# A change to a kernel

A Trainium2 kernel in raw Bass for eight cores. Each change is traced through the code before it is run; then its result is given, and at the end why.

## The inputs

The reference program's inputs, by name, type and shape, before any split over the cores:

~~~text
L0_attn_x: float32 [4, 1024, 128]
L0_attn_ln_w: float32 [128]
L0_attn_ln_b: float32 [128]
L0_attn_W_in: float32 [128, 512]
L0_attn_conv_w: float32 [256, 1, 4]
L0_attn_conv_b: float32 [256]
L0_attn_W_xproj: float32 [256, 136]
L0_attn_W_dt: float32 [8, 256]
L0_attn_b_dt: float32 [256]
L0_attn_A_log: float32 [256, 64]
L0_attn_D: float32 [256]
L0_attn_W_out: float32 [256, 128]
L0_ffn_wqkv: float32 [2, 128, 1536]
L0_ffn_q_scale: float32 [2, 64]
L0_ffn_k_scale: float32 [2, 64]
L0_ffn_wo: float32 [2, 512, 128]
L0_ffn_ln_g: float32 [2, 128]
L0_ffn_ln_b: float32 [2, 128]
L0_ffn_w1: float32 [2, 128, 682]
L0_ffn_b1: float32 [2, 682]
L0_ffn_w2: float32 [2, 341, 128]
L0_ffn_b2: float32 [2, 128]
L0_c: float32 [4, 128]
L0_wmod: float32 [128, 768]
~~~

## The kernel

This version passes the check below. Parts that the changes do not touch are left out, as marked.

~~~python
from contextlib import ExitStack
import numpy as np
import concourse.bass as bass
from concourse import mybir
F32 = mybir.dt.float32
BF16 = mybir.dt.bfloat16
ALU = mybir.AluOpType
ACT = mybir.ActivationFunctionType
AX = mybir.AxisListType.X
P = 128
BATCHES = 4
CORES = 8
PARTS = CORES // BATCHES
L = 1024
BANK = 512
# ... lines 16 to 28 left out
PAIRS = HEADS // 2
# ... lines 30 to 48 left out
BLOCKS = 2 * PAIRS
SQUARES = 2 * PAIRS
STEPS = NC2 * BLOCKS
# ... lines 52 to 79 left out
class Steps:
# ... lines 81 to 86 left out
    def wait(self, k=None):
        self.eng.wait_ge(self.sem, self.k if k is None else k)
# ... lines 89 to 98 left out
LATE_INV_AT = {1: range(0, 4)}
# ... lines 100 to 106 left out
def adaln_block(nc, x, vecs, W_in, conv_w, W_xproj, W_dt, A_log, W_out, wqkv, wo, w1, w2, wmod,
# ... lines 108 to 110 left out
    with ExitStack() as ctx:
# ... lines 112 to 115 left out
        ps = ctx.enter_context(nc.psum_tensor("ps", [P, 8, BANK], F32))
# ... lines 117 to 119 left out
        ident16 = sb("ident16", [P, P], BF16)
# ... lines 121 to 145 left out
        mask = sb("mask", [P, 2, BANK], BF16)
# ... lines 147 to 187 left out
        warm_tile = bc[:, 0:BANK // 2].bitcast(BF16)
# ... lines 189 to 233 left out
        names = """consts_in centre_in x0_in x1_in vecs_in warm_up mod_in mamba_in attn_in silu_c mod_ps mod_sb consts_ok prep_ok a_ok
            ln_dev ln_sq ln_var_ps ln_eps ln_rstd ln_bc ln_kept hres_ok gate_ok xn_ok xi_ps conv_ok xc_ps z_ps u_ok zs_ok
            wxt_ps wxt_ok wstep_ps wstep_ok bc_ps bc_ok b_out c_out dt_ps sp_abs sp_y sp_t sp_relu sp_ok du_ok up_free up_acc
            ct_ps ct_ok dbu_ok dbp_ok tail_ok da_ok h_ok hc_ok y_acc ht_ps ht_ok yt_acc y_up gated gated_t back_ps gated_up
            mix_ps x1_ok batch_ok
            ident16_ok qbd_ok w0_in w1_in w0_ok w1_ok hs_ok v_ps v_ok v_moved qk_ps sq_ok ss_ps halves_ok raw_ok
            norm_log norm_exp norm_min inv_ps qcol_ps q_ok k_ok
            sim_ps max_ok exp_ok sum_ok rsum_ok prob_ok pt_ps pt_ok o_ps o_ok wo_ps attn_ok fs_ok
            f_dev f_sq f_kept f_var f_eps f_rstd f_bc f_norm f_in rest_sum rest_ok ag_ps g_ok ff_ok w2_ps f_out
            end_ok stored
            vec_step act_step pool_step marks""".split()
        s = {n: sem(n) for n in names}
        b_in = [sem(f"b_in{k}") for k in range(ROWS_B)]
        c_in = [sem(f"c_in{k}") for k in range(C_PIECES)]
        mod_loads = [(wmod_s, wmod), (ident[:], k_ident)]
        x_in = [s["x0_in"], s["x1_in"]]
        mamba_loads = [(w_in, W_in),
                       (convw, conv_w[0:P].rearrange("d o k -> o (d k)").broadcast_to([P, P * TAPS])),
                       (conv_cols, conv_w[P:DI].rearrange("d o k -> d (o k)")),
                       (A, A_log.rearrange("(m p) n -> p m n", p=P)),
                       (w_x, W_xproj.rearrange("(m p) n -> p m n", p=P)),
                       (w_dt[0:RANK], W_dt),
                       (w_out, W_out.rearrange("(m p) n -> p m n", p=P))]
        def layer_loads(l):
            full = (FB - 1) * P
            return [(w_qkv[l], wqkv[l]), (tables[l], k_tables),
                    (w_o[l], wo[l].rearrange("(a p) n -> p a n", p=P)), (w_1[l], w1[l]),
                    (w_2[l][:, 0:FB - 1, :], w2[l, 0:full].rearrange("(a p) n -> p a n", p=P)),
                    (w_2[l][0:FROWS[-1], FB - 1, :], w2[l, full:HID])]
        N_LOADS = len(layer_loads(0))
        weights_in, weights_ok = [s["w0_in"], s["w1_in"]], [s["w0_ok"], s["w1_ok"]]
        def head_halves(w):
            return w[:, 0:2 * INNER].rearrange("p (h a d) -> p h a d", a=2, d=DH // 2)
        def table(act, name):
            act.sem_inc(s["marks"], 1)
            act.preload_act_table_set(name)
        block = ctx.enter_context(nc.Block())
        @block.sync
        def _(sp):
            for ch in range(NC2):
                sp.dma_start(xT[:, ch * BANK:(ch + 1) * BANK], x[:, ch * BANK:(ch + 1) * BANK]).then_inc(x_in[ch], 16)
            for dst, src in mod_loads:
                sp.dma_start(dst, src).then_inc(s["mod_in"], 16)
            for dst, src in mamba_loads:
                sp.dma_start(dst, src).then_inc(s["mamba_in"], 16)
            for dst, src in layer_loads(0):
                sp.dma_start(dst, src).then_inc(weights_in[0], 16)
            sp.dma_start(heads[:], k_heads).then_inc(s["consts_in"], 16)
            sp.dma_start(unhead[:], k_spread).then_inc(s["consts_in"], 16)
            def b_load(G):
                sp.dma_start(B_row[G % ROWS_B], b_rows[G:G + 1].broadcast_to([P, L])).then_inc(b_in[G % ROWS_B], 16)
            sp.wait_ge(s["bc_ok"], NC2)
            sp.dma_start(b_rows, bc[0:NS]).then_inc(s["b_out"], 16)
            sp.dma_start(c_rows, bc[NS:2 * NS, WARM:T0]).then_inc(s["c_out"], 16)
            sp.wait_ge(s["b_out"], 16)
            def c_load(k):
                states = slice(k * C_PIECE, (k + 1) * C_PIECE)
                sp.dma_start(C_up[:, states, :], c_rows[states].unsqueeze(0).broadcast_to([P, C_PIECE, UPRIGHT]))\
                    .then_inc(c_in[k], 16)
            for G in range(2):
                b_load(G)
            sp.wait_ge(s["c_out"], 16)
            c_load(0)
            for G in range(2, ROWS_B):
                b_load(G)
            for G in range(ROWS_B, NS):
                sp.wait_ge(s["dbu_ok"], G - ROWS_B + 1)
                sp.wait_ge(s["dbp_ok"], HALVES * (G - ROWS_B + 1))
                b_load(G)
                if G % C_PIECE == ROWS_B and G // C_PIECE + 1 < C_PIECES:
                    c_load(G // C_PIECE + 1)
            sp.wait_ge(s["batch_ok"], NC2)
            for dst, src in layer_loads(1):
                sp.dma_start(dst, src).then_inc(weights_in[1], 16)
            for l in range(LAYERS):
                sp.wait_ge(s["v_ok"], ATILES * (l + 1) + 2)
                sp.dma_start(vtok[0:WIN, 1:NWIN:2, :], vtok[WIN:P, 0:NWIN - 1:2, :]).then_inc(s["v_moved"], 16)
                sp.dma_start(vtok[WIN:P, 1:NWIN:2, :], vtok[0:WIN, 2:NWIN:2, :]).then_inc(s["v_moved"], 16)
            for ch, (c0, c1) in enumerate(FCOLS):
                sp.wait_ge(s["end_ok"], ch + 1)
                sp.dma_start(out[:, c0 - WIN:c1 - WIN], xT[:, A0 + c0:A0 + c1]).then_inc(s["stored"], 16)
# ... lines 315 to 320 stand in the diff
                return mm
            def on_all_rows(bank, ch, width):
                for t in range(len(blocks_of(width))):
                    n = min(P, width - t * P)
                    mm = pe.matmul(ps[:, bank, t * P:t * P + n], rstd[:, ch, t:t + 1].broadcast_to([P, P]),
                                   ident[:, P - n:], start=True, stop=True)
                return mm
            def deviations(src, waits):
                for ch in range(NC2):
                    pe.wait_ge(*waits[ch])
                    x_ch = src(ch)
                    pe.matmul(ps[:, 4 + ch, 0:x_ch.shape[1]], centre[:], x_ch, start=True, stop=True)\
                        .then_inc(s["ln_dev"], 1)
            def ln_variances(q):
                for ch in range(NC2):
                    pe.wait_ge(s["ln_sq"], NC2 * q + ch + 1)
                    variances(6 + ch, lnB, ch * BANK, LN_WIDTHS[q]).then_inc(s["ln_var_ps"], 1)
            def ln_roots(q):
                for ch in range(NC2):
                    pe.wait_ge(s["ln_rstd"], NC2 * q + ch + 1)
                    on_all_rows(6 + ch, ch, LN_WIDTHS[q]).then_inc(s["ln_bc"], 1)
            def chunk(ap, ch, width=BANK, first=0):
                return ap[:, first + ch * width:first + (ch + 1) * width]
            for name in ("pt_ps", "o_ps"):
                pe.sem_inc(s[name], 2)
            pe.wait_ge(s["warm_up"], 1)
            for k in range(WARM_UPS):
                pe.matmul(ps[:, 7, :], warm_tile[:, 0:P], warm_tile, start=True, stop=True)
            pe.wait_ge(s["centre_in"], 16)
            deviations(lambda ch: chunk(xT, ch), [(x_in[ch], 16) for ch in range(NC2)])
            ln_variances(0)
            pe.wait_ge(s["silu_c"], 1)
            pe.wait_ge(s["mod_in"], 16 * len(mod_loads))
            for j in range(6):
                mm = pe.matmul(ps[:, 0, j:j + 1], wmod_s[:, j * D:(j + 1) * D], silu_c[:], start=True, stop=True)
            mm.then_inc(s["mod_ps"], 1)
            ln_roots(0)
            deviations(lambda ch: chunk(hres, ch), [(s["hres_ok"], ch + 1) for ch in range(NC2)])
            ln_variances(1)
            ln_roots(1)
            pe.wait_ge(s["mamba_in"], 16 * len(mamba_loads))
            for m in range(HALVES):
                mm = pe.transpose(ps[0:RANK, 0, m * P:(m + 1) * P], w_x[:, m, 0:RANK], ident[:])
            mm.then_inc(s["wxt_ps"], 1)
            def step_weights():
                pe.wait_ge(s["wxt_ok"], 1)
                for m in range(HALVES):
                    mm = pe.matmul(ps[:, 1, m * DI:(m + 1) * DI], w_xT[:, m * P:(m + 1) * P], w_dt[0:RANK, :],
                                   start=True, stop=True, skip_group_check=True)
                mm.then_inc(s["wstep_ps"], 1)
            pe.wait_ge(s["prep_ok"], 1)
            for ch in range(NC2):
                pe.wait_ge(s["xn_ok"], ch + 1)
                pe.matmul(ps[:, 2 + ch, :], w_in[:, P:DI], chunk(xn, ch, first=TAPS - 1), start=True, stop=True)\
                    .then_inc(s["xi_ps"], 1)
                if ch == 0:
                    step_weights()
            pe.wait_ge(s["wstep_ok"], 1)
            for ch in range(NC2):
                for k in range(TAPS):
                    mm = pe.matmul(ps[:, ch, :], w_taps[:, k, :], chunk(xn, ch, first=k),
                                   start=(k == 0), stop=(k == TAPS - 1))
                mm.then_inc(s["xc_ps"], 1)
            pe.wait_ge(s["conv_ok"], 1)
            def raw_steps(m, ch):
                for k in (1, 0):
                    mm = pe.matmul(ps[:, 2 - 2 * m + ch, :], w_step[:, k, m * P:(m + 1) * P], chunk(u[:, k, :], ch),
                                   start=(k == 1), stop=(k == 0), skip_group_check=True)
                return mm
            pe.wait_ge(s["u_ok"], 2)
            raw_steps(0, 0).then_inc(s["dt_ps"], 1)
            pe.wait_ge(s["u_ok"], 3)
            raw_steps(0, 1).then_inc(s["dt_ps"], 1)
            raw_steps(1, 0)
            raw_steps(1, 1).then_inc(s["dt_ps"], 1)
            def bc_rows(ch):
                for m in range(HALVES):
                    mm = pe.matmul(ps[:, 4 + ch, :], w_x[:, m, RANK:], chunk(u[:, m, :], ch),
                                   start=(m == 0), stop=(m == HALVES - 1))
                mm.then_inc(s["bc_ps"], 1)
            pe.wait_ge(s["ln_kept"], NC2 * 2)
            for ch in range(NC2):
                bc_rows(ch)
            pe.wait_ge(s["ln_bc"], NC2 * 2)
            pe.wait_ge(s["xn_ok"], NC2)
            for b in range(T_BLOCKS):
                block_of = slice(TAPS - 1 + T0 + b * P, TAPS - 1 + T0 + (b + 1) * P)
                mm = pe.matmul(ps[:, 6 + b // 2, b % 2 * DI:(b % 2 + 1) * DI], xn[:, block_of], w_in[:, DI:],
                               start=(b % 2 == 0), stop=True, skip_group_check=True)
            mm.then_inc(s["z_ps"], 1)
            pe.wait_ge(s["bc_ok"], NC2)
            for m in range(HALVES):
                mm = pe.matmul(ps[:, 4, m * UPRIGHT:(m + 1) * UPRIGHT], w_in[:, DI + m * P:DI + (m + 1) * P],
                               xn[:, TAPS - 1 + WARM:TAPS - 1 + T0], start=(m == 0), stop=True, skip_group_check=True)
            mm.then_inc(s["z_ps"], 1)
            for b in range(T_BLOCKS):
                for m in range(HALVES):
                    mm = pe.matmul(ps[:, 5, b * NS:(b + 1) * NS], u[:, m, T0 + b * P:T0 + (b + 1) * P],
                                   w_x[:, m, RANK + NS:], start=(b == 0 and m == 0), stop=(m == HALVES - 1),
                                   skip_group_check=True)
            mm.then_inc(s["ct_ps"], 1)
            pe.wait_ge(s["up_free"], 1)
            for m in range(HALVES):
                mm = pe.matmul(ps[:, UP_BANK, m * UPRIGHT:(m + 1) * UPRIGHT], diagD[:, m, :], u[:, m, WARM:T0],
                               start=(m == 0), stop=False, skip_group_check=True)
            mm.then_inc(s["up_acc"], 1)
            pe.wait_ge(s["up_free"], HALVES)
            for b in range(T_BLOCKS):
                for m in range(HALVES):
                    mm = pe.matmul(ps[:, b // 2, b % 2 * DI + m * P:b % 2 * DI + (m + 1) * P],
                                   u[:, m, T0 + b * P:T0 + (b + 1) * P], diagD[:, m, :],
                                   start=(b % 2 == 0 and m == 0), stop=False, skip_group_check=True)
            mm.then_inc(s["y_acc"], 1)
            def turn_pair(G, k):
                bank = ps[:, HT_BANK if G < NS - 1 or k == 0 else 6, :]
                pe.wait_ge(s["h_ok"], HALVES * (G + 1))
                if G or k:
                    if G < NS - 1 or k == 0:
                        pe.wait_ge(s["ht_ok"], T_PAIRS * G + k)
                for b in range(2):
                    for m in range(HALVES):
                        tokens = slice(UPRIGHT + (2 * k + b) * P, UPRIGHT + (2 * k + b + 1) * P)
                        mm = pe.transpose(bank[:, b * DI + m * P:b * DI + (m + 1) * P], hst[G % STATES][:, m, tokens],
                                          ident[:])
                mm.then_inc(s["ht_ps"], 1)
            def sum_pair(G, k):
                pe.wait_ge(s["ht_ok"], T_PAIRS * G + k + 1)
                pe.matmul(ps[:, k, :], ident[:], turned_C[(T_PAIRS * G + k) % TURNS], start=False, stop=False,
                          skip_group_check=True).then_inc(s["yt_acc"], 1)
            def sum_upright(G):
                pe.wait_ge(s["hc_ok"], G + 1)
                pe.wait_ge(s["dbu_ok"], min(G + 5, NS))
                pe.matmul(ps[:, UP_BANK, 0:HALVES * UPRIGHT], ident[:], up_C[G % 2].rearrange("p a n -> p (a n)"),
                          start=False, stop=False, skip_group_check=True).then_inc(s["y_up"], 1)
            for G in range(NS):
                turn_pair(G, 0)
                if G:
                    sum_pair(G - 1, 1)
                    sum_upright(G - 1)
                turn_pair(G, 1)
                sum_pair(G, 0)
            sum_upright(NS - 1)
            sum_pair(NS - 1, 1)
            pe.wait_ge(s["h_ok"], HALVES * NS)
            for k in range(T_PAIRS):
                pe.wait_ge(s["gated_t"], k + 1)
                for b in range(2):
                    for m in range(HALVES):
                        mm = pe.transpose(ps[:, 7 - 4 * k, m * DI + b * P:m * DI + (b + 1) * P],
                                          gated_t[:, 2 * k + b, m * P:(m + 1) * P], ident[:])
                mm.then_inc(s["back_ps"], 1)
            for ch in range(NC2):
                pe.wait_ge(s["gated"], ch + 1)
                if ch == 0:
                    pe.wait_ge(s["gated_up"], 1)
                for m in range(HALVES):
                    mm = pe.matmul(ps[:, 4 + ch, 0:LW], w_out[:, m, :], chunk(zs[:, m, :], ch, LW),
                                   start=(m == 0), stop=(m == HALVES - 1))
# ... lines 479 to 485 stand in the diff
                col = (j // PAIRS) * INNER + (j % PAIRS) * P
                if j == 0:
                    pe.wait_ge(s["hs_ok"], NC2 * l + ch + 1)
                if j == 1 and l:
                    pe.wait_ge(s["f_out"], NC2 * (l - 1) + ch + 2)
                pe.wait_ge(s["halves_ok"], STEPS * l + st + 1)
                bank = 2 * (st % 2)
                pe.matmul(ps[:, bank, 0:c1 - c0], w_qkv[l][:, col:col + P], hs[:, c0:c1], start=True, stop=True)
                pe.matmul(ps[:, bank + 1, 0:c1 - c0], w_rot[l][:, col:col + P], hs[:, c0:c1],
                          start=True, stop=True).then_inc(s["qk_ps"], 1)
            def values(l, t):
                n = ATILES * l + t
                pe.wait_ge(s["v_ok"], n + 1)
                pe.matmul(ps[:, 6 + n % 2, :], hs[:, t * P:(t + 1) * P], w_qkv[l][:, 2 * INNER:],
                          start=True, stop=True).then_inc(s["v_ps"], 1)
            def norms(l, st):
                ch, kind = st // BLOCKS, st % BLOCKS // PAIRS
                first = st - st % PAIRS
                pe.wait_ge(s["sq_ok"], STEPS * l + first + PAIRS + 2)
                width = CCOLS[ch][1] - CCOLS[ch][0]
                for hp in range(PAIRS):
                    mm = pe.matmul(ps[hp * GRP:(hp + 1) * GRP, 4 + ch, 0:width], heads[:, kind, :],
                                   qsq[:, (first + hp) % SQUARES, 0:width], start=(kind == 0), stop=(kind == 1),
                                   skip_group_check=True)
                mm.then_inc(s["ss_ps"], 1)
            def query_norms(l, ch):
                pe.wait_ge(s["norm_min"], NC2 * l + ch + 1)
                c0 = CCOLS[ch][0]
                for w in range(max(ch * CWIN, 1), (ch + 1) * CWIN):
                    cols = slice(w * WIN - c0, (w + 1) * WIN - c0)
                    for h in range(2):
                        mm = pe.matmul(ps[h * DH:(h + 1) * DH, 4 + ch, w % CWIN * PAIRS:(w % CWIN + 1) * PAIRS],
                                       ninv[:, cols], ident[:, h:P:GRP],
                                       start=True, stop=True)
                mm.then_inc(s["qcol_ps"], 1)
            def inverse(l, f):
                ch, hp = f // PAIRS, f % PAIRS
                pe.wait_ge(s["norm_min"], NC2 * l + ch + 1)
                rows = slice(hp * GRP, (hp + 1) * GRP)
                if f > 1:
                    pe.wait_ge(s["k_ok"], NC2 * PAIRS * l + f)
                else:
                    pe.wait_ge(s["v_ok"], ATILES * (l + 1) + 2)
                width = CCOLS[ch][1] - CCOLS[ch][0]
                pe.matmul(ps[:, 6 + f % 2, 0:width], unhead[rows, :], ninv[rows, 0:width],
                          start=True, stop=True).then_inc(s["inv_ps"], 1)
            def scores(l, w):
                n = NWIN * l + w
                pe.wait_ge(s["exp_ok"], n + 1)
                if w < 2:
                    pe.wait_ge(s["halves_ok"], STEPS * l + STEPS - 2 + 3)
                if (w + 1) % CWIN in (0, 1):
                    pe.wait_ge(s["k_ok"], PAIRS * (NC2 * l + (w + 1) // CWIN + 1) + 1)
                pe.matmul(ps[:, n % 2, :], ident16[:], mask[:, min(w, 1), :], start=True, stop=False,
                          skip_group_check=True)
                for hp in range(PAIRS):
                    mm = pe.matmul(ps[:, n % 2, hp * P:(hp + 1) * P], qbd[:, hp, w + 1, :],
                                   kT[:, hp, w * WIN:(w + 2) * WIN], start=False, stop=True, skip_group_check=True)
                mm.then_inc(s["sim_ps"], 1)
            def turn(l, w):
                n = NWIN * l + w
                pe.wait_ge(s["prob_ok"], n + 3)
                pe.wait_ge(s["pt_ok"], n + 1)
                for hp in range(PAIRS):
                    mm = pe.transpose(ps[:, 2 + n % 2, hp * P:(hp + 1) * P], pr[:, n % 2, hp * P:(hp + 1) * P], ident[:])
                mm.then_inc(s["pt_ps"], 1)
            def weigh(l, w):
                n = NWIN * l + w
                pe.wait_ge(s["pt_ok"], n + 3)
                if w % 2:
                    pe.wait_ge(s["v_moved"], 32 * (l + 1))
                pe.wait_ge(s["o_ok"], n + 1)
                for hp in range(PAIRS):
                    for h in range(2):
                        head = slice(hp * P + h * DH, hp * P + (h + 1) * DH)
                        mm = pe.matmul(ps[h * DH:(h + 1) * DH, 4, hp * WIN:(hp + 1) * WIN], vtok[:, w, head],
                                       pT[:, n % 2, head], start=True, stop=True, skip_group_check=True)
                mm.then_inc(s["o_ps"], 1)
            def ffn(l, what, ch, f):
                K = NC2 * l + ch
                c0, c1 = FCOLS[ch]
                width = c1 - c0
                if what == "wo":
                    pe.wait_ge(s["o_ok"], NWIN * l + c1 // WIN)
                    if K and ch == 0:
                        pe.wait_ge(s["f_in"], K)
                    for hp in range(PAIRS):
                        mm = pe.matmul(ps[:, WO_BANKS[ch], 0:width], w_o[l][:, hp, :], oT[:, hp, c0 - WIN:c1 - WIN],
                                       start=(hp == 0), stop=(hp == PAIRS - 1))
                    mm.then_inc(s["wo_ps"], 1)
                if what == "dev":
                    pe.wait_ge(s["fs_ok"], K + 1)
                    if ch:
                        pe.wait_ge(s["f_in"], K)
                    else:
                        pe.wait_ge(s["attn_ok"], K + 1)
                    pe.matmul(ps[:, 5, 0:width], centre[:], fs[:, c0:c1], start=True, stop=True).then_inc(s["f_dev"], 1)
                if what == "var":
                    pe.wait_ge(s["f_sq"], K + 1)
                    pe.wait_ge(s["f_kept"], K + 1)
                    variances(5, fsq, 0, width).then_inc(s["f_var"], 1)
                if what == "norm":
                    pe.wait_ge(s["f_rstd"], K + 1)
                    on_all_rows(5, ch, width).then_inc(s["f_bc"], 1)
                if what == "ag":
                    rows, o = FROWS[f], f * P
                    a_bank, g_bank = row_banks(ch, f, l == LAYERS - 1)
                    pe.wait_ge(s["f_in"], K + 1)
                    if f == 0 and K:
                        if K <= NC2 * (LAYERS - 1):
                            pe.wait_ge(s["f_out"], K + 1)
                        else:
                            pe.wait_ge(s["end_ok"], K - NC2 * (LAYERS - 1))
                    apart = row_banks(ch, 1, l == LAYERS - 1) != row_banks(ch, 0, l == LAYERS - 1)
                    before = f - 1 if apart else f
                    if before > 0:
                        pe.wait_ge(s["ff_ok"], FB * K + before)
                    pe.matmul(ps[0:rows, a_bank, 0:width], w_1[l][:, o:o + rows], fin[:, c0:c1], start=True, stop=True)
                    pe.matmul(ps[0:rows, g_bank, 0:width], w_1[l][:, HID + o:HID + o + rows], fin[:, c0:c1],
                              start=True, stop=True).then_inc(s["ag_ps"], 1)
                if what == "w2":
                    for k, rows in enumerate(FROWS):
                        pe.wait_ge(s["ff_ok"], FB * K + k + 1)
                        mm = pe.matmul(ps[:, W2_BANKS[ch], 0:width], w_2[l][0:rows, k, :], abuf[0:rows, k, 0:width],
                                       start=(k == 0), stop=(k == FB - 1))
                    mm.then_inc(s["w2_ps"], 1)
            pe.wait_ge(s["attn_in"], 16)
            pe.wait_ge(s["consts_in"], 32)
            pe.wait_ge(s["ident16_ok"], 1)
            for l in range(LAYERS):
                pe.wait_ge(weights_in[l], 16 * N_LOADS)
                pe.wait_ge(weights_ok[l], N_SCALED)
                for st in range(STEPS + 1):
                    if st < STEPS:
                        project(l, st)
                    for f in INV_AT.get(st, ()):
                        inverse(l, f)
                    for t in VALUES_AT.get(st, ()):
                        values(l, t)
                    if st == STEPS:
                        scores(l, 0)
                    if st and st % PAIRS == 0:
                        norms(l, st - 1)
                    if st == QUERY_NORMS_AT:
                        query_norms(l, 0)
                    for piece in FFN_IN_PROJ.get(st, ()):
# ... lines 632 to 637 stand in the diff
                        turn(l, g - 2)
                    for piece in FFN_IN_ATTN.get(g, ()):
                        ffn(l, *piece)
                    if g >= 3:
                        weigh(l, g - 3)
# ... lines 643 to 648 stand in the diff
            for pieces in FFN_IN_PROJ.values():
                for piece in pieces:
                    ffn(LAYERS - 1, *piece)
        @block.scalar
        def _(act):
            own = Steps(act, s["act_step"])
            def ln_squares(q):
                width = LN_WIDTHS[q]
                for ch in range(NC2):
                    act.wait_ge(s["ln_dev"], NC2 * q + ch + 1)
                    act.activation(lnB[:, ch * BANK:ch * BANK + width], ps[:, 4 + ch, 0:width],
                                   ACT.Square).then_inc(s["ln_sq"], 1)
            def ln_eps(q):
                tiles = len(blocks_of(LN_WIDTHS[q]))
                for ch in range(NC2):
                    act.wait_ge(s["ln_var_ps"], NC2 * q + ch + 1)
                    act.activation(ln_var[:, ch, 0:tiles], ps[:, 6 + ch, 0:tiles], ACT.Identity, bias=epsv[:, 0:1]).then_inc(s["ln_eps"], 1)
            act.dma_start(centre[:], k_centre).then_inc(s["centre_in"], 16)
            act.dma_start(vec_s[:], vecs).then_inc(s["vecs_in"], 16)
            act.wait_ge(s["vecs_in"], 16)
            act.activation(silu_c[:], at["c"], ACT.Silu).then_inc(s["silu_c"], 1)
            act.wait_ge(s["consts_ok"], 1)
            for q in range(2):
                ln_squares(q)
                ln_eps(q)
            act.wait_ge(s["wxt_ps"], 1)
            act.copy(w_xT, ps[0:RANK, 0, 0:DI]).then_inc(s["wxt_ok"], 1)
            act.wait_ge(s["wstep_ps"], 1)
            act.copy(w_step.rearrange("p a n -> p (a n)"), ps[:, 1, 0:HALVES * DI]).then_inc(s["wstep_ok"], 1)
            for m, src, cols, ready in ((0, ps[:, 0, :], slice(0, BANK), (s["xc_ps"], 1)),
                                        (1, u[:, 1, :], slice(0, L), (s["conv_ok"], 1)),
                                        (0, ps[:, 1, :], slice(BANK, L), (s["xc_ps"], 2))):
                act.wait_ge(*ready)
                act.activation(u[:, m, cols], src, ACT.Silu, bias=at["conv_b"][:, m:m + 1]).then_inc(s["u_ok"], 1)
            table(act, EXP)
            for k, (m, cols) in enumerate(SPANS):
                y = spY[:, m, cols]
                act.wait_ge(s["dt_ps"], k + 1)
                act.activation(y, banks(2 - 2 * m)[:, cols], ACT.Abs, bias=at["b_dt"][:, m:m + 1]).then_inc(s["sp_abs"], 1)
                act.wait_ge(s["sp_abs"], k + 1)
                act.activation(y, y, ACT.Exp, scale=-1.0).then_inc(s["sp_y"], 1)
                act.wait_ge(s["sp_y"], k + 1)
                act.activation(spT[:, m, cols], y, ACT.Identity, scale=-0.25, bias=epsv[:, 4:5]).then_inc(s["sp_t"], 1)
            for m in range(HALVES):
                act.activation(banks(2 - 2 * m), banks(2 - 2 * m), ACT.Relu, bias=at["b_dt"][:, m:m + 1])\
                    .then_inc(s["sp_relu"], 1)
            act.wait_ge(s["mamba_in"], 16 * len(mamba_loads))
            own.done(act.activation(A, A, ACT.Exp))
            own.wait()
            act.mul(A, A, -1.0).then_inc(s["a_ok"], 1)
            act.wait_ge(s["sp_y"], len(SPANS))
            table(act, LOG)
            for m in range(HALVES):
                act.activation(spL[:, m, :], spY[:, m, :], ACT.Ln, bias=epsv[:, 1:2]).then_inc(s["sp_ok"], 1)
            table(act, SILU)
            act.wait_ge(s["z_ps"], 1)
            act.activation(zt.rearrange("p a n -> p (a n)"), banks(6), ACT.Silu).then_inc(s["zs_ok"], 1)
            act.wait_ge(s["z_ps"], 2)
            act.activation(zs[:, :, 0:UPRIGHT], ps[:, 4, 0:HALVES * UPRIGHT].rearrange("p (a n) -> p a n", a=HALVES),
                           ACT.Silu).then_inc(s["zs_ok"], 1)
            act.wait_ge(s["ct_ps"], 1)
            act.copy(C_cols.rearrange("p a n -> p (a n)"), ps[:, 5, 0:T_BLOCKS * NS]).then_inc(s["ct_ok"], 1)
            def decays(G, m):
                if G:
                    act.wait_ge(s["h_ok"], HALVES * (G - 1) + m + 1)
                act.activation(decay(m), steps[:, m, :], ACT.Exp, scale=A[:, m, G:G + 1]).then_inc(s["da_ok"], 1)
            def turned_outputs(G, k):
                n = T_PAIRS * G + k
                bank = ps[:, HT_BANK if G < NS - 1 or k == 0 else 6, :]
                act.wait_ge(s["ht_ps"], n + 1)
                if n >= TURNS:
                    act.wait_ge(s["yt_acc"], n - TURNS + 1)
                for b in range(2):
                    o = act.activation(turned_C[n % TURNS][:, b * DI:(b + 1) * DI], bank[:, b * DI:(b + 1) * DI], ACT.Copy,
                                       scale=C_cols[:, 2 * k + b, G:G + 1])
                o.then_inc(s["ht_ok"], 1)
            act.wait_ge(s["sp_ok"], HALVES)
            act.wait_ge(s["zs_ok"], 2)
            act.wait_ge(s["ct_ok"], 1)
            table(act, EXP)
# ... lines 729 to 746 left out
            def squares(l, st):
                n = STEPS * l + st
# ... lines 749 to 812 left out
            for l in range(LAYERS):
                for st in range(STEPS + 1):
                    if st == ACT_NORM_AT:
                        table(act, LOG_EXP)
                    if st < STEPS:
# ... lines 818 to 844 left out
        def _(dve):
# ... lines 846 to 868 left out
            dve.memset(warm_tile, 1.0).then_inc(s["warm_up"], 1)
# ... lines 870 to 907 left out
            dve.tensor_copy(ident16[:], ident[:]).then_inc(s["ident16_ok"], 1)
# ... lines 909 to 1017 left out
            dve.sem_inc(s["halves_ok"], 2)
# ... lines 1019 to 1045 left out
            def halves(l, st):
                ch, j = st // BLOCKS, st % BLOCKS
                n = STEPS * l + st
# ... lines 1049 to 1056 left out
                dve.tensor_tensor(qrot[:, st % 2, :, 0:c1 - c0], ps[:, 2 * (st % 2):2 * (st % 2) + 2, 0:c1 - c0],
                                  tables[l][:, t:t + 2, c0:c1], ALU.mult).then_inc(s["halves_ok"], 1)
# ... lines 1059 to 1073 left out
            def second_head(l, st):
# ... lines 1075 to 1078 left out
                dve.wait_ge(s["halves_ok"], STEPS * l + st + 3)
# ... lines 1080 to 1087 left out
            def scaled(l, f):
# ... lines 1089 to 1091 left out
                dve.wait_ge(s["raw_ok"], STEPS * l + ch * BLOCKS + PAIRS + hp + 3)
# ... lines 1093 to 1174 left out
            for l in range(LAYERS):
                for st in range(STEPS + 1):
                    for f in SCALED_AT.get(st, ()):
                        scaled(l, f)
                    if st < STEPS:
# ... lines 1180 to 1189 left out
                for g in range(NWIN + 3):
# ... lines 1191 to 1200 left out
                    if g == min(LATE_INV_AT):
                        query_norms(l, 1)
                    for j in LATE_INV_AT.get(g, ()):
# ... lines 1204 to 1214 left out
        def _(pool):
# ... lines 1216 to 1226 left out
            pool.dma_start(mask[:], k_mask).then_inc(s["attn_in"], 16)
# ... lines 1228 to 1272 left out
            def raw(l, st):
                ch, j = st // BLOCKS, st % BLOCKS
                hp, n = j % PAIRS, STEPS * l + st
                c0, c1 = CCOLS[ch]
                pool.wait_ge(s["halves_ok"], n + 3)
# ... lines 1278 to 1304 left out
            for l in range(LAYERS):
                for st in range(STEPS + 1):
                    if st < STEPS:
# ... lines 1308 to 1339 left out
def constants(part):
# ... lines 1341 to 1353 left out
    mask = np.stack([np.concatenate([usual if part else first] * PAIRS, 1), np.concatenate([usual] * PAIRS, 1)], 1)
    mask = np.concatenate([mask, mask], 0).astype(np.float32)
# ... lines 1356 to 1367 left out
    return {"k_ident": ident, "k_centre": centre, "k_heads": heads, "k_spread": spread, "k_mask": mask,
# ... lines 1369 to 1378 left out
    for core in range(CORES):
# ... lines 1380 to 1393 left out
    for core in range(CORES):
# ... lines 1395 to 1401 left out
~~~

## The check

Each version is built for the chip and then run in the instruction-level simulator with its race detector on. The run must end, and the outputs must be finite and agree with the reference within bounds. A version can fail by a data race, a semaphore race, a deadlock, NaN or inf, wrong values, a read of memory that it has not written, or a refusal by the build. The simulator fills memory that was never written with NaN and refuses most reads of bytes that still belong to an earlier tile.

## Change 1, to the kernel above

~~~diff
--- before.py
+++ after.py
@@ -315,6 +315,10 @@
             sp.wait_ge(s["stored"], 16 * NC2)
         @block.tensor
         def _(pe):
+            def keep_awake(n, left=None, right=None):
+                for k in range(n):
+                    pe.matmul(ps[:, 3, :], warm_tile[:, 0:P] if left is None else left,
+                              warm_tile if right is None else right, start=True, stop=True, skip_group_check=True)
             def variances(bank, squares, t0, width):
                 for t, c in enumerate(blocks_of(width)):
                     mm = pe.matmul(ps[:, bank, t:t + 1], squares[:, t0 + c:t0 + c + P], mean_col[:], start=True, stop=True)
@@ -479,7 +483,11 @@
                 mm.then_inc(s["mix_ps"], 1)
             deviations(lambda ch: chunk(xT, ch, CW, A0), [(s["x1_ok"], ch + 1) for ch in range(NC2)])
             ln_variances(2)
+            pe.wait_ge(s["attn_in"], 16)
+            pe.wait_ge(s["ident16_ok"], 1)
+            keep_awake(2, ident16[:], mask[:, 0, :])
             ln_roots(2)
+            keep_awake(5, ident16[:], mask[:, 0, :])
             def project(l, st):
                 ch, j = st // BLOCKS, st % BLOCKS
                 c0, c1 = CCOLS[ch]
@@ -632,6 +640,8 @@
                         if l:
                             ffn(l - 1, *piece)
                 for g in range(NWIN + 3):
+                    if g == min(LATE_INV_AT):
+                        keep_awake(5, ident16[:], mask[:, 0, :])
                     if g + 1 < NWIN:
                         scores(l, g + 1)
                     if 2 <= g < NWIN + 2:
@@ -643,6 +653,8 @@
                     if g == min(LATE_INV_AT):
                         query_norms(l, 1)
                     for j in LATE_INV_AT.get(g, ()):
+                        if j == 2:
+                            keep_awake(3, ident16[:], mask[:, 0, :])
                         inverse(l, PAIRS + j)
                 for piece in FFN_BETWEEN[l]:
                     ffn(l, *piece)
~~~

### Trace

1. The hunks, in order:
 - `keep_awake(n, left, right)` is defined: n matmuls into all 512 columns of bank 3, `start=True`, with no wait and no increment.
 - Around `ln_roots(2)`: waits on `attn_in` 16 and `ident16_ok` 1, two matmuls before the roots, five after.
 - At g = 1 (`min(LATE_INV_AT)`): five matmuls before `scores(l, 2)`.
 - Inside the late inverses at g = 1: three matmuls before `inverse(l, PAIRS + 2)`.

2. Operands. Every call passes `ident16[:]` ([128,128] BF16) and `mask[:, 0, :]` ([128,512] BF16). The output is 512 fp32 columns, exactly one bank. The original `scores` uses the same operand pair. The default `warm_tile` path, which would read the reused `bc` storage, is never taken. The operands are legal.

3. Who writes the operands? `pool.dma_start(mask[:], k_mask).then_inc(s["attn_in"], 16)` and `dve.tensor_copy(ident16[:], ident[:]).then_inc(s["ident16_ok"], 1)`. Both waits precede the first call. Could moving them forward deadlock? The copy at line 907 is far before the DVE layer loops, and the mask load is near the head of Pool's stream. Neither printed line waits on PE's LN 2 work. The waits further down remain and pass at once.

4. Bank 3 around `ln_roots(2)`. The earlier writer is `ps[:, 7 - 4 * k, ...]`, bank 3 for k = 1. Can its reader still be busy? PE has passed `gated` >= 1 and >= 2 before the mix matmuls, then `x1_ok` 1 and 2, and x1 depends on the mixed result. The gated reader's body is left out, but the printed chain places both gated increments first. `up_free` and the dt reads lie further back. The next PE writer is `project(0, 1)`, banks 2 and 3. The Trainium skill says matmuls start and complete in program order, so that write follows the dummies. `ln_roots(2)` uses banks 6 and 7. No conflict is shown here.

5. Bank 3 at g = 1. With a [P, 2, 512] mask made of PAIRS windows of 128, PAIRS = 4, so BLOCKS = 8 and STEPS = 16. `project(l, st)` writes `bank = 2 * (st % 2)` and the next one: st 0 gives 0,1; st 7 gives 2,3; st 14 gives 0,1; st 15 gives 2,3. Their DVE reader is `ps[:, 2 * (st % 2):2 * (st % 2) + 2, ...]` in `halves`, which for st 15 reads banks 2 and 3. Its completion gives `halves_ok` = 16l + 18, because of the initial `sem_inc` of 2.

6. Does PE wait for that 18 before the g = 1 dummies? In layer 0:
 - `project(0, 15)` waits for `halves_ok` 16, step 13.
 - `scores(0, 0)` and, at g = 0, `scores(0, 1)` wait for `STEPS - 2 + 3` = 17, step 14. That protects banks 0 and 1 only.
 - `norms(0, 15)` waits for `sq_ok` 12 + 4 + 2 = 18, all sixteen squares.
 - `scores(0, 0)` waits for `k_ok` 5, the first chunk's keys; `exp_ok` 1 and 2 concern score banks.
 
 No direct wait reaches `halves_ok` 18.

7. Could `sq_ok` 18 imply it? Only if `squares` consumes what follows `halves`. Its body is left out, as are the waits at the head of `halves`. `project` protects its banks by `halves_ok` alone, which fits either order. Could `k_ok` 5 imply it? Only if chunk 0's last key scaling sits behind `halves(15)` on DVE, and `SCALED_AT` is left out. Neither closes the question; the explicit 17 for bank 0 in `scores` suggests that keys do not cover even step 14.

8. The original first rewrite of banks 2 and 3 after projection is `turn`, from g = 2, behind `prob_ok` n + 3, after softmax work. The new write is one iteration before any such wait. On the printed lines PE can write bank 3 while DVE still reads it for step 15. The Trainium skill says that TensorE writing and VectorE reading one bank and quadrant together is a collision, with wrong data for the reader. This is the same for l = 1, with 34 needed and 33 waited.

9. The three matmuls at j = 2 follow `query_norms(l, 1)`, which waits for `norm_min` 2l + 2, and inverses f = 4 and 5, waiting `k_ok` 8l + 4 and 8l + 5. They are later than the unguarded five and do not mend them. `turn(l, 0)` comes afterwards on PE and overwrites its own columns, so no dummy value reaches a transpose.

10. Forecast: the operands and the early calls close. The ranking fault is the g = 1 burst into bank 3, whose only printed `halves_ok` guard is one step short of `halves(l, 15)`. An unseen dependency through `squares` or `scaled` could still order it. A race on bank 3 is expected first; wrong values would come after it.

Verdict before the run: it fails with a data race (chance of passing: 27 in 100).

### Result

The version failed with a data race.

~~~text
PsumBankConflict: PSUM bank conflict (core 0): PE WRITE(ps) and the earlier DVE READ(ps) both use PSUM bank 3, partitions 0-31, and nothing orders them: the earlier instruction is DVE instruction #449 and engine PE is only synchronized with DVE instructions through #448.
Prior Instruction I-5204 : DVE TensorTensor wait:S[q_ok]>=8 out=[dt.float32@arena_set+25130:[[35700, 128], [1, 640]]] in=[dt.float32@ps_set+1024:[[4096, 128], [512, 2], [1, 320]], dt.float32@first_weights_set+5738:[[6698, 128], [640, 2], [1, 320]]] op=AluOpType.mult  update:S[halves_ok]++1
Current Instruction I-1807 :  PE Matmult out=[dt.float32@ps_set+1536:[[4096, 128], [1, 512]]] in=[dt.bfloat16@mask_set:[[1024, 128], [1, 512]], dt.bfloat16@ident16_set:[[128, 128], [1, 128]]] start_tensor_calc=True stop_tensor_calc=True tile_size=(128, 128) tile_position=(0, 0) 
~~~

## Trying a fix

Steps 5 and 6 found it: DVE #449 updates `halves_ok` and reads two 320-column banks from 1024, banks 2 and 3, as `halves(0, 15)` does. PE is ordered only through #448 when I-1807 writes bank 3. The burst needs `halves_ok` 18, or 34 in layer 1.

~~~diff
--- before.py
+++ after.py
@@ -642,4 +642,5 @@
                 for g in range(NWIN + 3):
                     if g == min(LATE_INV_AT):
+                        pe.wait_ge(s["halves_ok"], STEPS * (l + 1) + 2)
                         keep_awake(5, ident16[:], mask[:, 0, :])
                     if g + 1 < NWIN:
~~~

The wait counts the last projection read of each layer, so all five matmuls follow it, and the three at `j == 2` follow in PE order. The DVE product needs only work that precedes this point, so no deadlock is expected. The next `halves_ok` increment needs a later `project`, so it is ordered after the wait. The remaining risk is a left-out reader of bank 3, or a feed-forward piece using it in layer 1. Chance of passing: 88 in 100.

The patched version passed the check.

The run confirms that the wait orders the last projection read before the burst in this check, without deadlock; the patched version was not run on a chip. The patch cures the fault and keeps every filler matmul; the overlap of the g = 1 burst with that read, which it removes, was the fault itself. The forecast's claims on what the DVE product needs, and on the next `halves_ok` increment, rested on left-out waits in `halves`.

## Why change 1 failed

The deciding rule is in the PSUM page of the Trainium skill: a TensorE write and a VectorE read of one bank and quadrant must be kept apart, so the write has to be ordered after the last reader, here by the count that this reader raises.

In the kernel before the change the only printed filler matmuls are the warm-ups, which write bank 7. The first printed later writer of bank 3 is `turn(0, 1)`, at g = 3, behind `prob_ok`.

On a chip, overlap raises an error and gives wrong data (not run).

The trace in hindsight. The forecast was right, for the right cause. Steps 5 and 6 decided it, and their numbers hold, as do 18 for `sq_ok`, 5 for `k_ok`, and 34 against 33 for l = 1.

Step 3 is false in "The copy at line 907": the omission ends there, so it is 908.

Step 7 left open whether `squares` or `scaled` orders the read. The message settles that nothing does. Its remark on keys and step 14 was a guess. It is false that `project` protects its banks "by `halves_ok` alone": at j = 1 in layer 1 it also waits for `f_out` before it writes banks 2 and 3. Step 8 rested on left-out bank tables of the feed-forward pieces. Step 9 names the wrong turn for l = 0: `turn(0, 0)` writes bank 2, and it is `turn(0, 1)` that overwrites bank 3; that no dummy value reaches a transpose still holds. The message names no conflict for the early calls of step 4, and the patched version keeps them and passed.

To carry over. When filler matmuls are put into a PSUM bank that a pipeline uses, compare the last reader's semaphore value with the largest value PE has waited for by then; if that value is short, look for another wait of PE that can only be met after that read. A wait sized for the other pair of banks can be one short.
